# A change to a kernel

A Trainium2 kernel in Tile for eight cores. Each change is traced through the code before it is run; then its result is given, and at the end why.

## The inputs

From the reference program:

~~~python
kernel_name = 'mk_prb_d1_jaxref_r8_ec6bf3'
_drawn_inputs = setup_float32
def setup_float32(seed: int=0):
    np.random.seed(seed)
    _w = jnp.asarray
    def _L0_attn_setup():
        import jax, jax.numpy as jnp
        import numpy as np
        import math
        EMB = 128
        HEADS = 16
        B, S = (2, 256)
        key = jax.random.key(0)
        k_x, k_wq, k_bq, k_wu, k_bu = jax.random.split(key, 5)
        lim = 1.0 / math.sqrt(EMB)
        x = jax.random.normal(k_x, (B, S, EMB), dtype=jnp.float32)
        wq = jax.random.uniform(k_wq, (EMB, EMB), jnp.float32, -lim, lim)
        bq = jax.random.uniform(k_bq, (EMB,), jnp.float32, -lim, lim)
        wu = jax.random.uniform(k_wu, (EMB, EMB), jnp.float32, -lim, lim)
        bu = jax.random.uniform(k_bu, (EMB,), jnp.float32, -lim, lim)
        return {'x': x, 'wq': wq, 'bq': bq, 'wu': wu, 'bu': bu}
    _L0_attn_in = _L0_attn_setup()
    def _L0_ffn_setup():
        import jax, jax.numpy as jnp
        import numpy as np
        D_IN, D_HID = (128, 512)
        def _ternary(key, shape):
            return jax.random.randint(key, shape, -1, 2).astype(jnp.float32)
        def _tlin(x, w, s):
            return jnp.einsum('bsi,oi->bso', x, w) * s
        key = jax.random.key(0)
        ks = jax.random.split(key, 12)
        inv = lambda fan: 1.0 / np.sqrt(fan).astype(np.float32)
        return {'x': jax.random.normal(ks[0], (4, 256, D_IN), dtype=jnp.float32), 'w1_w': _ternary(ks[1], (D_HID, D_IN)), 'w1_s': jax.random.uniform(ks[2], (D_HID,), dtype=jnp.float32) * inv(D_IN), 'w2_w': _ternary(ks[3], (D_HID, D_IN)), 'w2_s': jax.random.uniform(ks[4], (D_HID,), dtype=jnp.float32) * inv(D_IN), 'h1_w': _ternary(ks[5], (D_HID, D_HID)), 'h1_s': jax.random.uniform(ks[6], (D_HID,), dtype=jnp.float32) * inv(D_HID), 'h2_w': _ternary(ks[7], (D_HID, D_HID)), 'h2_s': jax.random.uniform(ks[8], (D_HID,), dtype=jnp.float32) * inv(D_HID), 'w3_w': _ternary(ks[9], (D_IN, D_HID)), 'w3_s': jax.random.uniform(ks[10], (D_IN,), dtype=jnp.float32) * inv(D_HID)}
    _L0_ffn_in = _L0_ffn_setup()
    _d = {'L0_attn_x': _L0_attn_in['x'], 'L0_attn_wq': _L0_attn_in['wq'], 'L0_attn_bq': _L0_attn_in['bq'], 'L0_attn_wu': _L0_attn_in['wu'], 'L0_attn_bu': _L0_attn_in['bu'], 'L0_ffn_w1_w': _L0_ffn_in['w1_w'], 'L0_ffn_w1_s': _L0_ffn_in['w1_s'], 'L0_ffn_w2_w': _L0_ffn_in['w2_w'], 'L0_ffn_w2_s': _L0_ffn_in['w2_s'], 'L0_ffn_h1_w': _L0_ffn_in['h1_w'], 'L0_ffn_h1_s': _L0_ffn_in['h1_s'], 'L0_ffn_h2_w': _L0_ffn_in['h2_w'], 'L0_ffn_h2_s': _L0_ffn_in['h2_s'], 'L0_ffn_w3_w': _L0_ffn_in['w3_w'], 'L0_ffn_w3_s': _L0_ffn_in['w3_s']}
    _x0 = _d['L0_attn_x']
    _d['L0_attn_x'] = jax.random.normal(jax.random.fold_in(jax.random.key(0), 1), (32, 256, 128), dtype=_x0.dtype)
    del _x0
    return _d
def setup_float32(seed=0):
    import zlib
    import numpy as np
    out = dict(_drawn_inputs(seed))
    spreads = {}
    factors = {}
    for name, (base, spread) in spreads.items():
        noise = np.random.default_rng([zlib.crc32(name.encode()), seed]).standard_normal(out[name].shape)
        drawn = base * np.exp(spread * noise) if base else spread * noise
        out[name] = jnp.asarray(drawn.astype(out[name].dtype))
    for name, factor in factors.items():
        out[name] = (out[name] * factor).astype(out[name].dtype)
    return out
def setup_inputs():
    return {k: jnp.asarray(v).astype(jnp.bfloat16) for k, v in setup_float32(0).items()}
~~~

## The kernel

This version passes the check below.

~~~python
from contextlib import ExitStack
from concourse import mybir
from concourse.masks import make_identity
from concourse.replica_groups import get_cc_xor_peer_info
F32 = mybir.dt.float32
BF = mybir.dt.bfloat16
AF = mybir.ActivationFunctionType
OP = mybir.AluOpType
AX = mybir.AxisListType
ET = mybir.EngineType
def input_shard_spec():
    return {"L0_attn_x": (("core_a", "core_b", "hbm"), None, None)}
def kernel(tc, ins, outs):
    with ExitStack() as st:
        _body(tc, ins, outs, st)
def _body(tc, ins, outs, st):
    nc = tc.nc
    out = outs[0]
    x_d = ins["L0_attn_x"]
    sb = st.enter_context(tc.sbuf_pool(name="sb", bufs=1))
    pp = st.enter_context(tc.sbuf_pool(name="pp", bufs=3))
    early = st.enter_context(ExitStack())
    psS = early.enter_context(tc.psum_pool(name="psS", bufs=3))
    psM = early.enter_context(tc.psum_pool(name="psM", bufs=2))
    st.enter_context(tc.manual_schedule(engines={ET.PE, ET.Activation, ET.DVE, ET.SP, ET.Pool}))
    def sbt(name, shape, dt=BF):
        return sb.tile(shape, dt, name=name)
    def big():
        return psS.tile([128, 2, 512], F32, name="S")
    def bank():
        return psM.tile([128, 512], F32, name="M")
    cur = [None]
    evac = []
    def flush():
        for f in evac:
            f()
        evac.clear()
    def slot(first=False):
        if first or cur[0] is None:
            flush()
            cur[0] = bank()
            return cur[0][:, 0:256]
        return cur[0][:, 256:512]
    xs = sbt("xs", [128, 4, 2, 128])
    xv = x_d.rearrange("b (p a) e -> p b a e", a=2)
    nc.sync.dma_start(out=xs[:, 0:2], in_=xv[:, 0:2])
    nc.scalar.dma_start(out=xs[:, 2:4], in_=xv[:, 2:4])
    zz = sbt("zz", [128, 512])
    nc.vector.memset(zz[:], 0.0)
    bq4 = sbt("bq4", [128, 16])
    nc.vector.memset(bq4[:], 0.0)
    eps = sbt("eps", [128, 1], F32)
    nc.vector.memset(eps[:], 1e-5)
    scr = sbt("scr", [128, 2], F32)
    nc.scalar.activation(out=scr[:, 0:1], in_=eps[:], func=AF.Sqrt)
    wqz = sbt("wqz", [128, 16, 32])
    nc.vector.memset(wqz[:], 0.0)
    wqn = sbt("wqn", [128, 128])
    nc.scalar.dma_start(out=wqn[:], in_=ins["L0_attn_wq"][:, :])
    def tload(name, kc, n):
        t = sbt(name + "_t", [128, kc, n])
        for ci in range(kc):
            nc.sync.dma_start_transpose(out=t[:, ci, :], in_=ins[name][:, 128 * ci:128 * ci + 128])
        return t
    def bload(name, n):
        t = sbt(name + "_b", [128, n])
        nc.sync.dma_start(out=t[:], in_=ins[name].rearrange("(o e) -> o e", o=1).to_broadcast([128, n]))
        return t
    w1b = bload("L0_ffn_w1_s", 512)
    w1r = tload("L0_ffn_w1_w", 1, 512)
    w2b = bload("L0_ffn_w2_s", 512)
    w2r = tload("L0_ffn_w2_w", 1, 512)
    h1b = bload("L0_ffn_h1_s", 512)
    h1r = tload("L0_ffn_h1_w", 4, 512)
    bub = bload("L0_attn_bu", 128)
    wun = sbt("wun", [128, 128])
    nc.sync.dma_start(out=wun[:], in_=ins["L0_attn_wu"][:, :])
    h2b = bload("L0_ffn_h2_s", 512)
    h2r = tload("L0_ffn_h2_w", 4, 512)
    s3b = bload("L0_ffn_w3_s", 128)
    w3r = tload("L0_ffn_w3_w", 4, 128)
    ident = sbt("ident", [128, 128])
    make_identity(nc, ident[:])
    I32 = sbt("I32", [128, 4, 8])
    nc.gpsimd.tensor_copy(I32[:], ident[:].rearrange("p (x q) -> p x q", x=4)[:, :, 0:8])
    bqT = ins["L0_attn_bq"].rearrange("(j d) -> d j", d=8)
    for r in range(4):
        nc.gpsimd.dma_start(out=bq4[32 * r:32 * r + 8, :], in_=bqT)
    w1T = sbt("w1T", [128, 1, 512])
    w2T = sbt("w2T", [128, 1, 512])
    h1T = sbt("h1T", [128, 4, 512])
    h2T = sbt("h2T", [128, 4, 512])
    w3T = sbt("w3T", [128, 4, 128])
    def wscale(o, i, b, ci):
        nc.gpsimd.tensor_tensor(out=o[:, ci], in0=i[:, ci], in1=b[:], op=OP.mult)
    wt = big()
    def warm(n):
        for _ in range(n):
            nc.tensor.matmul(wt[:, 0, :], lhsT=zz[:, 0:128], rhs=zz[:], start=True, stop=True, skip_group_check=True)
    st6 = sbt("st6", [128, 8, 6], F32)
    mv = sbt("mv", [128, 8, 2], F32)
    sd = sbt("sd", [128, 8], F32)
    rstd = sbt("rstd", [128, 8], F32)
    xn = sbt("xn", [128, 8, 128])
    xT = sbt("xT", [128, 1024])
    def stats(i):
        nc.vector.bn_stats(out=st6[:, i, :], in_=xs[:, i // 2, i % 2, :])
    def aggr(hf):
        for i in range(4 * hf, 4 * hf + 4):
            nc.vector.bn_aggr(out=mv[:, i, :], in_=st6[:, i, :])
    def rs(hf):
        s4 = slice(4 * hf, 4 * hf + 4)
        nc.vector.reciprocal(out=rstd[:, s4], in_=sd[:, s4])
    def sq(hf):
        s4 = slice(4 * hf, 4 * hf + 4)
        nc.scalar.activation(out=sd[:, s4], in_=mv[:, s4, 1], func=AF.Sqrt, bias=eps[:, 0:1])
    def nrm_v(i):
        nc.vector.tensor_scalar(out=xn[:, i, :], in0=xs[:, i // 2, i % 2, :], scalar1=mv[:, i, 0:1],
                                scalar2=rstd[:, i:i + 1], op0=OP.subtract, op1=OP.mult)
    def nrm_p(i):
        nc.gpsimd.tensor_scalar(out=xn[:, i, :], in0=xs[:, i // 2, i % 2, :], scalar1=mv[:, i, 0:1],
                                scalar2=rstd[:, i:i + 1], op0=OP.subtract, op1=OP.mult)
    def tr_mm(tv, srcs):
        for q, sr in enumerate(srcs):
            nc.tensor.transpose(tv[:, q * 128:q * 128 + 128], sr, ident[:])
    def bf(ap):
        return ap.bitcast(BF)
    xb = bf(big()[:, 0, :])
    xc = bf(bank()[:])
    warm(8)
    tr_mm(xb[:, 0:128], [wqn[:]])
    for i in range(4):
        stats(i)
    aggr(0)
    sq(0)
    for i in range(4, 8):
        stats(i)
    rs(0)
    aggr(1)
    sq(1)
    nc.scalar.activation(out=scr[:, 1:2], in_=eps[:], func=AF.Silu)
    nc.scalar.copy(wqz[:, :, 0:8], xb[:, 0:128].rearrange("p (j d) -> p j d", d=8))
    wscale(w1T, w1r, w1b, 0)
    for i in range(4):
        nrm_v(i)
    rs(1)
    nrm_p(7)
    nrm_v(4)
    warm(3)
    tr_mm(xc[:, 0:512], [xn[:, i, :] for i in range(4)])
    nc.vector.tensor_copy(xT[:, 0:512], xc[:, 0:512])
    nrm_v(5)
    nrm_v(6)
    wscale(w2T, w2r, w2b, 0)
    for ci in range(4):
        wscale(h1T, h1r, h1b, ci)
    Vsb = sbt("Vsb", [128, 16, 2, 4, 9])
    nc.gpsimd.memset(Vsb[:, :, :, :, 8:9], 1.0)
    wur = sbt("wur", [128, 2, 4, 2, 2, 8])
    resid = sbt("resid", [128, 8, 128], F32)
    res2 = sbt("res2", [128, 8, 128], F32)
    ones = sbt("ones", [128, 1])
    nc.gpsimd.memset(ones[:], 1.0)
    def pool_late():
        wv = wun[:].rearrange("e (h b j d) -> e h j b d", h=2, b=4, j=2)
        for h in range(2):
            for jj in range(2):
                nc.gpsimd.tensor_copy(wur[:, jj, :, h], wv[:, h, jj].rearrange("e b (o d) -> e b o d", o=1).to_broadcast([128, 4, 2, 8]))
        nc.gpsimd.tensor_tensor(out=resid[:], in0=xs[:].rearrange("p b a e -> p (b a) e"),
                                in1=bub[:].rearrange("p (o e) -> p o e", o=1).to_broadcast([128, 8, 128]), op=OP.add)
    KX = sbt("KX", [128, 16, 16, 16])
    sil = sbt("sil", [128, 4, 1024])
    hT = sbt("hT", [128, 4, 1024])
    def q_mm(pv, y0, ny, j0, n, late=False):
        for jj in range(n):
            for r in range(4):
                nc.tensor.matmul(pv[32 * r:32 * r + 32, jj].rearrange("k y (a q) -> k y a q", a=2), lhsT=wqz[:, j0 + jj, :],
                                 rhs=xT[:, 256 * r:256 * r + 256].rearrange("k (a y q) -> k y a q", a=2, y=16)[:, y0:y0 + ny],
                                 start=True, stop=True, skip_group_check=True)
        def ev():
            nc.vector.tensor_tensor(out=KX[:, y0:y0 + ny, j0:j0 + n].rearrange("k y j q -> k j y q"), in0=pv,
                                    in1=bq4[:, j0:j0 + n].rearrange("k (j o q) -> k j o q", o=1, q=1).to_broadcast([128, n, ny, 16]), op=OP.add)
        if late:
            evac.append(ev)
        else:
            ev()
    def q_piece(y0):
        q_mm(big()[:].rearrange("k t (j y q) -> k (t j) y q", j=8, y=4), y0, 4, 0, 16)
    def q_late(jq, first=False):
        q_mm(slot(first).rearrange("k (j y q) -> k j y q", j=2, y=8), 8, 8, 2 * jq, 2, True)
    def a_piece(u, ps=None):
        hf, c = u // 4, u % 4
        ps = bank()[:] if ps is None else ps
        cs = slice(512 * hf, 512 * hf + 512)
        nc.tensor.matmul(ps, lhsT=w1T[:, 0, 128 * c:128 * c + 128], rhs=xT[:, cs], start=True, stop=True, skip_group_check=True)
        return lambda: nc.scalar.activation(out=sil[:, c, cs], in_=ps, func=AF.Silu)
    def b_chunk(k):
        cs = slice(256 * k, 256 * k + 256)
        t = big()
        for c in range(4):
            nc.tensor.matmul(t[:, c // 2, 256 * (c % 2):256 * (c % 2) + 256], lhsT=w2T[:, 0, 128 * c:128 * c + 128], rhs=xT[:, cs],
                             start=True, stop=True, skip_group_check=True)
        nc.vector.tensor_tensor(out=hT[:, :, cs], in0=t[:].rearrange("p t (c q) -> p (t c) q", c=2), in1=sil[:, :, cs], op=OP.mult)
    def b_piece(c, k, first=False):
        cs = slice(256 * k, 256 * k + 256)
        ps = slot(first)
        nc.tensor.matmul(ps, lhsT=w2T[:, 0, 128 * c:128 * c + 128], rhs=xT[:, cs], start=True, stop=True, skip_group_check=True)
        def ev():
            nc.vector.tensor_tensor(out=hT[:, c, cs], in0=ps, in1=sil[:, c, cs], op=OP.mult)
        evac.append(ev)
    def v_piece(y4, first=False):
        ps = slot(first)
        for y in range(4):
            for h in range(2):
                o = (2 * y + h) * 32
                nc.tensor.matmul(ps[:, o:o + 32], lhsT=KX[:, y4 + y, 8 * h:8 * h + 8].rearrange("k j q -> k (j q)"),
                                 rhs=I32[:].rearrange("p x i -> p (x i)"), start=True, stop=True, skip_group_check=True)
        def ev():
            nc.vector.tensor_copy(Vsb[:, y4:y4 + 4, :, :, 0:8].rearrange("p y h x i -> p (y h x) i"),
                                  ps.rearrange("p (k i) -> p k i", i=8))
        evac.append(ev)
    SC = 1.0 / (128.0 ** 0.5)
    On = sbt("On", [128, 16, 2, 4, 8])
    OT = sbt("OT", [128, 2, 4, 16, 8])
    rec = sbt("rec", [128, 16, 8], F32)
    okm = sbt("okm", [128, 16, 8])
    pre = sbt("pre", [128, 4, 1024])
    g1 = sbt("g1", [128, 4, 1024])
    g2 = sbt("g2", [128, 4, 1024])
    Ps = {}
    nxt = [None]
    def idle(n, w=512):
        if nxt[0] is None:
            nxt[0] = big()
        for _ in range(n):
            nc.tensor.matmul(nxt[0][:, 0, 0:w], lhsT=zz[:, 0:128], rhs=zz[:, 0:w], start=True, stop=True, skip_group_check=True)
    def fill(y):
        Ss = [nxt[0] if nxt[0] is not None else big(), big()]
        nxt[0] = None
        for h in range(2):
            for r in range(4):
                nc.tensor.matmul(Ss[r // 2][:, r % 2, 256 * h:256 * h + 256],
                                 lhsT=KX[32 * r:32 * r + 32, y, 8 * h:8 * h + 8].rearrange("k j q -> k (j q)"),
                                 rhs=KX[32 * r:32 * r + 32, y].rearrange("k j q -> k (j q)"), start=True, stop=True, skip_group_check=True)
        P = pp.tile([128, 4, 2, 256], BF, name="P")
        Ps[y] = (P, Ss)
    def expo(y, rp):
        P, Ss = Ps[y]
        nc.scalar.activation(out=P[:, 2 * rp:2 * rp + 2].rearrange("p r h q -> p (r h q)"), in_=Ss[rp][:].rearrange("p r q -> p (r q)"),
                             func=AF.Exp, scale=SC)
    Oe = sbt("Oe", [128, 16, 72], F32)
    def av_mm(po, P, y):
        pov = po.rearrange("p (k i) -> p k i", i=9)
        for r in range(4):
            for hq in range(2):
                for h in range(2):
                    nc.tensor.matmul(pov[:, 4 * (r // 2) + 2 * hq + r % 2, :], lhsT=P[:, r, h, 128 * hq:128 * hq + 128],
                                     rhs=Vsb[:, y, h, r, :], start=h == 0, stop=h == 1, skip_group_check=True)
    def av(y):
        P, _ = Ps[y]
        flush()
        cur[0] = bank()
        av_mm(cur[0][:, 0:72], P, y)
        def ev():
            nc.vector.tensor_copy(Oe[:, y, :], cur[0][:, 0:72])
        evac.append(ev)
    def norm_a(y0, n, eng):
        pk = Oe[:, y0:y0 + n].rearrange("p y (k i) -> p (y k) i", i=9)
        rk = rec[:, y0:y0 + n].rearrange("p y k -> p (y k)")
        nc.vector.reciprocal(out=rk, in_=pk[:, :, 8])
        nc.vector.tensor_scalar(out=okm[:, y0:y0 + n].rearrange("p y k -> p (y k)"), in0=pk[:, :, 8], scalar1=1e30, scalar2=None, op0=OP.is_le)
        eng.tensor_tensor(out=On[:, y0:y0 + n].rearrange("p y h x d -> p (y h x) d"), in0=pk[:, :, 0:8],
                          in1=rk.rearrange("p (k o) -> p k o", o=1).to_broadcast([128, 8 * n, 8]), op=OP.mult)
    def norm_b(y0, n):
        for xh in range(2):
            nc.vector.transpose(out=OT[:, xh, :, y0:y0 + n].rearrange("p k y q -> p y k q"),
                                in_=On[:, y0:y0 + n, xh].rearrange("p y x d -> p y (x d)"))
    def h1_piece(k, co, first=False):
        cs = slice(256 * k, 256 * k + 256)
        ps = slot(first)
        for ci in range(4):
            nc.tensor.matmul(ps, lhsT=h1T[:, ci, 128 * co:128 * co + 128], rhs=hT[:, ci, cs], start=ci == 0, stop=ci == 3, skip_group_check=True)
        def ev():
            nc.vector.tensor_copy(pre[:, co, cs], ps)
        evac.append(ev)
    WUZ = sbt("WUZ", [128, 2, 2, 128])
    mx = sbt("mx", [128, 2], F32)
    wuT = sbt("wuT", [128, 2, 128])
    def wu_tr(first=False):
        ps = slot(first)
        for k in range(2):
            nc.tensor.matmul(ps[:, k * 128:k * 128 + 128], lhsT=wur[:, k].rearrange("e b h x d -> e (b h x d)"), rhs=ident[:],
                             start=True, stop=True, skip_group_check=True)
        def ev():
            nc.vector.tensor_copy(wuT[:], ps.rearrange("p (k e) -> p k e", k=2))
            for xq in range(2):
                nc.gpsimd.tensor_scalar(out=WUZ[:, :, xq, :], in0=wuT[:], scalar1=mx[:, xq:xq + 1], scalar2=None, op0=OP.mult)
        evac.append(ev)
    def wu_mm(As):
        for a, A in enumerate(As):
            for xh in range(2):
                for k in range(2):
                    nc.tensor.matmul(A[:, 256 * xh:256 * xh + 256], lhsT=OT[:, xh, 2 * k + a].rearrange("p y q -> p (y q)"),
                                     rhs=WUZ[:, k].rearrange("p x e -> p (x e)"), start=k == 0, stop=k == 1, skip_group_check=True)
            nc.vector.tensor_tensor(out=res2[:, a::2], in0=A[:].rearrange("p (x e) -> p x e", x=4), in1=resid[:, a::2], op=OP.add)
    a_piece(0)()
    warm(1)
    tr_mm(xb[:, 512:1024], [xn[:, i, :] for i in range(4, 8)])
    nc.vector.tensor_copy(xT[:, 512:1024], xb[:, 512:1024])
    a_piece(1)()
    ab = big()
    acts = [a_piece(2, ab[:, 0, :]), a_piece(3, ab[:, 1, :])]
    for f in acts:
        f()
    q_piece(0)
    a_piece(4)()
    q_piece(4)
    a_piece(5)()
    b_chunk(0)
    a_piece(6)()
    b_chunk(1)
    a_piece(7)()
    idle(2)
    fill(0)
    nc.vector.tensor_reduce(out=mx[:], in_=ident[:].rearrange("p (b x d) -> p x b d", b=8, x=2), axis=AX.XY, op=OP.add)
    L = lambda f, *a: (lambda first: f(*a, first))
    H = [L(h1_piece, n // 4, n % 4) for n in range(16)]
    B = [L(b_piece, n % 4, n // 4) for n in range(16)]
    Q = [L(q_late, n) for n in range(8)]
    V = [L(v_piece, 4 * k) for k in range(4)]
    jobs = [[V[0], H[0], H[1]], [H[2], Q[0]], [Q[1], Q[2], V[1]], [H[3], Q[3]], [H[4], Q[4]], [H[5], Q[5]], [Q[6], Q[7], B[8]],
            [H[6], V[2], B[9]], [H[7], B[10], B[11]], [H[8], V[3]], [H[9], B[12], B[13]], [H[10], B[14], B[15]], [H[11], wu_tr],
            [H[12]], [], []]
    def run_jobs(js):
        for i, j in enumerate(js):
            j(i % 2 == 1)
    JD = [0, 1, 1, 1, 1, 1, 1, 2, 2, 1, 1, 1, 1, 1, 2, 2]
    for y in range(16):
        expo(y, 0)
        expo(y, 1)
        if y == 0:
            cur[0] = bank()
            run_jobs(jobs[y])
            flush()
        if y + 1 < 16:
            idle(JD[y])
            fill(y + 1)
        if y:
            av(y - 1)
            run_jobs(jobs[y])
            flush()
        if y and y % 4 == 0:
            norm_a(y - 4, 4, nc.gpsimd)
            pool_late() if y == 4 else None
        elif 4 < y < 11:
            i = (0, 1, 2, None, 3, 4)[y - 5]
            if i is not None and i < 4:
                wscale(h2T, h2r, h2b, i)
            elif i == 4:
                for ci in range(4):
                    wscale(w3T, w3r, s3b, ci)
        if y > 4 and y % 4 == 2:
            norm_b(y - 6, 4)
    H[13](True)
    H[14](False)
    av(15)
    H[15](False)
    flush()
    norm_a(12, 4, nc.vector)
    norm_b(12, 4)
    early.close()
    psH = st.enter_context(tc.psum_pool(name="psH", bufs=3, reuse_waits="tile"))
    psY = st.enter_context(tc.psum_pool(name="psY", bufs=5, reuse_waits="tile"))
    def ybank():
        return psY.tile([128, 512], F32, name="Y")
    def cols(t, u):
        if u < 6:
            return t[:, :, 128 * u:128 * u + 128]
        return t[:, :, 768:1024].rearrange("p c (a q) -> p c a q", a=2)[:, :, :, 64 * (u - 6):64 * (u - 6) + 64]
    def gelu1(c0, n):
        nc.scalar.activation(out=g1[:, :, c0:c0 + n], in_=pre[:, :, c0:c0 + n], func=AF.Gelu)
    for c0, n in ((0, 128), (128, 128), (256, 256), (512, 256), (768, 256)):
        gelu1(c0, n)
    Hs = {}
    Ys = {}
    def h2_mm(u):
        H = Hs[u] = psH.tile([128, 512], F32, name="H")
        rhs = cols(g1, u)
        for co in range(4):
            for ci in range(4):
                o = H[:, 128 * co:128 * co + 128]
                nc.tensor.matmul(o if u < 6 else o.rearrange("p (a q) -> p a q", a=2), lhsT=h2T[:, ci, 128 * co:128 * co + 128], rhs=rhs[:, ci],
                                 start=ci == 0, stop=ci == 3, skip_group_check=True)
        iv = H[:].rearrange("p (c q) -> p c q", c=4) if u < 6 else H[:].rearrange("p (c a q) -> p c a q", c=4, a=2)
        nc.scalar.activation(out=cols(g2, u), in_=iv, func=AF.Gelu)
    def fin(k):
        Y = ybank()
        if k < 3:
            Ys[k] = Y[:, 0:256].rearrange("p (a e) -> p a e", a=2)
            lts = [cols(g2, 2 * k + a) for a in range(2)]
        else:
            q = 64 * (k - 3)
            Ys[k] = Y[q:q + 64, 0:256].rearrange("p (a e) -> p a e", a=2)
            lts = [cols(g2, k + 3)[:, :, a] for a in range(2)]
        for a in range(2):
            for ci in range(4):
                nc.tensor.matmul(Ys[k][:, a], lhsT=lts[a][:, ci], rhs=w3T[:, ci, :], start=ci == 0, stop=ci == 3, skip_group_check=True)
    sok = sbt("sok", [1, 1], F32)
    bad = sbt("bad", [1, 1], mybir.dt.int32)
    h2_mm(0)
    h2_mm(1)
    h2_mm(2)
    okp = ybank()
    nc.tensor.matmul(okp[0:1, 0:128], lhsT=ones[:], rhs=okm[:].rearrange("p y k -> p (y k)"), start=True, stop=True, skip_group_check=True)
    nc.vector.tensor_reduce(out=sok[:], in_=okp[0:1, 0:128], axis=AX.X, op=OP.min)
    nc.vector.tensor_scalar(out=bad[:], in0=sok[:], scalar1=127.5, scalar2=None, op0=OP.is_lt)
    wu_mm((ybank(), ybank()))
    h2_mm(3)
    fin(0)
    h2_mm(4)
    h2_mm(5)
    fin(1)
    h2_mm(6)
    fin(2)
    h2_mm(7)
    fin(3)
    fin(4)
    mrow = sbt("mrow", [128, 4, 2], F32)
    PF = sbt("PF", [128, 4, 2, 256])
    PT = sbt("PT", [128, 4, 2, 256])
    def exact():
        Z = [Hs[5], Hs[6], Hs[7]]
        for y in range(16):
            for r in range(4):
                S = Z[r % 3][:].rearrange("p (h q) -> p h q", h=2)
                m = mrow[:, r]
                for h in range(2):
                    nc.tensor.matmul(S[:, h], lhsT=KX[32 * r:32 * r + 32, y, 8 * h:8 * h + 8].rearrange("k j q -> k (j q)"),
                                     rhs=KX[32 * r:32 * r + 32, y].rearrange("k j q -> k (j q)"), start=True, stop=True, skip_group_check=True)
                nc.vector.tensor_reduce(out=m, in_=S, axis=AX.X, op=OP.max)
                nc.vector.tensor_scalar(out=m, in0=m, scalar1=-SC, scalar2=None, op0=OP.mult)
                for h in range(2):
                    nc.scalar.activation(out=PF[:, r, h], in_=S[:, h], func=AF.Exp, scale=SC, bias=m[:, h:h + 1])
            for t in range(2):
                tv = bf(Z[t][:])
                for r in range(2):
                    for hk in range(2):
                        for hq in range(2):
                            o = 512 * r + 256 * hk + 128 * hq
                            nc.tensor.transpose(tv[:, o:o + 128], PF[:, 2 * t + r, hq, 128 * hk:128 * hk + 128], ident[:])
                nc.vector.tensor_copy(PT[:, 2 * t:2 * t + 2].rearrange("p r h q -> p (r h q)"), tv)
            av_mm(Z[2][:, 0:72], PT, y)
            nc.vector.tensor_copy(Oe[:, y, :], Z[2][:, 0:72])
        norm_a(0, 16, nc.vector)
        norm_b(0, 16)
        wu_mm(Z[0:2])
    evs = [sbt("ev%d" % k, [128, 8, 256]) for k in range(4)]
    for e in evs:
        nc.gpsimd.memset(e[:, 1:8], 0.0)
    parts = [(0, 0, 128), (1, 0, 128), (2, 0, 128), (3, 0, 64), (3, 64, 64)]
    evk = [evs[b][q:q + n] for b, q, n in parts]
    ov = out.rearrange("(R b) (p a) e -> p R b (a e)", R=8, a=2)
    with tc.collective(replica_groups=[list(range(8))], shared_outs=[e[:] for e in evs], sems=5) as cc:
        cc.wait_entry_barrier(synchronizes=[e[:] for e in evs])
        unsafe = nc.values_load(bad[0:1, 0:1], min_val=0, max_val=1)
        with tc.If(unsafe > 0):
            exact()
        for k, (b, q, n) in enumerate(parts):
            nc.vector.tensor_tensor(out=evk[k][:, 0, :].rearrange("p (a e) -> p a e", a=2), in0=Ys[k], in1=res2[q:q + n, 2 * b:2 * b + 2], op=OP.add)
        for arm in tc.SwitchCoreId([ET.Pool, ET.SP], n=128):
            r = arm.logical % 8
            for k, (b, q, n) in enumerate(parts):
                if r == 0:
                    peers = [get_cc_xor_peer_info(arm.logical ^ i, i) for i in range(1, 8)]
                    cc.wait_inc(cc.sems[k], sum(bin(p.peer_dma_mask).count("1") for p in peers), acquire=[evk[k]])
                    nc.sync.dma_start(out=ov[q:q + n, :, b, :], in_=evk[k])
                else:
                    p = get_cc_xor_peer_info(arm.logical, r)
                    cc.remote_dma(evk[k][:, r, :], evk[k][:, 0, :], remote_sem=cc.sems[k], pid=p.peer_pid,
                                  routing_id=p.peer_routing_id, dma_engine_mask=p.peer_dma_mask)
~~~

## The check

Each version is built for the chip and then run in the instruction-level simulator with its race detector on. The run must end, and the outputs must be finite and agree with the reference within bounds. A version can fail by a data race, a semaphore race, a deadlock, NaN or inf, wrong values, a read of memory that it has not written, or a refusal by the build. The simulator fills memory that was never written with NaN and refuses most reads of bytes that still belong to an earlier tile. Tile gives a tile its slot at its first write; tiles of one tag take their slots in the order in which the code first writes them, while other ready work may be reordered; a deadlock over slots is found when the kernel is built.

## Change 1, to the kernel above

~~~diff
--- before.py
+++ after.py
@@ -29,18 +29,23 @@
         return psS.tile([128, 2, 512], F32, name="S")
     def bank():
         return psM.tile([128, 512], F32, name="M")
-    cur = [None]
+    cur = [None, 2]
     evac = []
     def flush():
         for f in evac:
             f()
         evac.clear()
-    def slot(first=False):
-        if first or cur[0] is None:
+        cur[1] = 2
+    def slot():
+        if cur[1] == 2:
             flush()
-            cur[0] = bank()
+            cur[:] = bank(), 1
             return cur[0][:, 0:256]
+        cur[1] = 2
         return cur[0][:, 256:512]
+    def full():
+        flush()
+        return bank()
     xs = sbt("xs", [128, 4, 2, 128])
     xv = x_d.rearrange("b (p a) e -> p b a e", a=2)
     nc.sync.dma_start(out=xs[:, 0:2], in_=xv[:, 0:2])
@@ -125,21 +130,30 @@
             nc.tensor.transpose(tv[:, q * 128:q * 128 + 128], sr, ident[:])
     def bf(ap):
         return ap.bitcast(BF)
+    wqt = bf(wt[:, 1, :])[:, 0:128]
     xb = bf(big()[:, 0, :])
     xc = bf(bank()[:])
-    warm(8)
-    tr_mm(xb[:, 0:128], [wqn[:]])
+    Vsb = sbt("Vsb", [128, 16, 2, 4, 9])
+    wur = sbt("wur", [128, 2, 4, 2, 2, 8])
+    resid = sbt("resid", [128, 8, 128], F32)
+    res2 = sbt("res2", [128, 8, 128], F32)
+    ones = sbt("ones", [128, 1])
+    On = sbt("On", [128, 16, 4, 2, 2, 8])
+    nc.gpsimd.memset(Vsb[:, :, :, :, 8:9], 1.0)
+    nc.gpsimd.memset(ones[:], 1.0)
+    warm(7)
+    tr_mm(wqt, [wqn[:]])
     for i in range(4):
         stats(i)
     aggr(0)
     sq(0)
+    nc.scalar.copy(wqz[:, :, 0:8], wqt.rearrange("p (j d) -> p j d", d=8))
     for i in range(4, 8):
         stats(i)
     rs(0)
     aggr(1)
     sq(1)
-    nc.scalar.activation(out=scr[:, 1:2], in_=eps[:], func=AF.Silu)
-    nc.scalar.copy(wqz[:, :, 0:8], xb[:, 0:128].rearrange("p (j d) -> p j d", d=8))
+    nc.scalar.activation(out=scr[:, 1:2], in_=eps[:], func=AF.Exp)
     wscale(w1T, w1r, w1b, 0)
     for i in range(4):
         nrm_v(i)
@@ -154,62 +168,50 @@
     wscale(w2T, w2r, w2b, 0)
     for ci in range(4):
         wscale(h1T, h1r, h1b, ci)
-    Vsb = sbt("Vsb", [128, 16, 2, 4, 9])
-    nc.gpsimd.memset(Vsb[:, :, :, :, 8:9], 1.0)
-    wur = sbt("wur", [128, 2, 4, 2, 2, 8])
-    resid = sbt("resid", [128, 8, 128], F32)
-    res2 = sbt("res2", [128, 8, 128], F32)
-    ones = sbt("ones", [128, 1])
-    nc.gpsimd.memset(ones[:], 1.0)
+    nc.gpsimd.memset(On[:, :, :, 1], 0.0)
     def pool_late():
         wv = wun[:].rearrange("e (h b j d) -> e h j b d", h=2, b=4, j=2)
         for h in range(2):
             for jj in range(2):
-                nc.gpsimd.tensor_copy(wur[:, jj, :, h], wv[:, h, jj].rearrange("e b (o d) -> e b o d", o=1).to_broadcast([128, 4, 2, 8]))
+                nc.gpsimd.tensor_copy(wur[:, jj, :, :, h], wv[:, h, jj].rearrange("e b (o d) -> e b o d", o=1).to_broadcast([128, 4, 2, 8]))
         nc.gpsimd.tensor_tensor(out=resid[:], in0=xs[:].rearrange("p b a e -> p (b a) e"),
                                 in1=bub[:].rearrange("p (o e) -> p o e", o=1).to_broadcast([128, 8, 128]), op=OP.add)
     KX = sbt("KX", [128, 16, 16, 16])
     sil = sbt("sil", [128, 4, 1024])
     hT = sbt("hT", [128, 4, 1024])
-    def q_mm(pv, y0, ny, j0, n, late=False):
+    def q_mm(pv, y0, j0, n):
         for jj in range(n):
             for r in range(4):
                 nc.tensor.matmul(pv[32 * r:32 * r + 32, jj].rearrange("k y (a q) -> k y a q", a=2), lhsT=wqz[:, j0 + jj, :],
-                                 rhs=xT[:, 256 * r:256 * r + 256].rearrange("k (a y q) -> k y a q", a=2, y=16)[:, y0:y0 + ny],
+                                 rhs=xT[:, 64 * y0:64 * y0 + 256].rearrange("k (a y r q) -> k r y a q", a=2, y=4, r=4)[:, r],
                                  start=True, stop=True, skip_group_check=True)
-        def ev():
-            nc.vector.tensor_tensor(out=KX[:, y0:y0 + ny, j0:j0 + n].rearrange("k y j q -> k j y q"), in0=pv,
-                                    in1=bq4[:, j0:j0 + n].rearrange("k (j o q) -> k j o q", o=1, q=1).to_broadcast([128, n, ny, 16]), op=OP.add)
-        if late:
-            evac.append(ev)
-        else:
-            ev()
-    def q_piece(y0):
-        q_mm(big()[:].rearrange("k t (j y q) -> k (t j) y q", j=8, y=4), y0, 4, 0, 16)
-    def q_late(jq, first=False):
-        q_mm(slot(first).rearrange("k (j y q) -> k j y q", j=2, y=8), 8, 8, 2 * jq, 2, True)
-    def a_piece(u, ps=None):
-        hf, c = u // 4, u % 4
-        ps = bank()[:] if ps is None else ps
-        cs = slice(512 * hf, 512 * hf + 512)
-        nc.tensor.matmul(ps, lhsT=w1T[:, 0, 128 * c:128 * c + 128], rhs=xT[:, cs], start=True, stop=True, skip_group_check=True)
-        return lambda: nc.scalar.activation(out=sil[:, c, cs], in_=ps, func=AF.Silu)
-    def b_chunk(k):
+    def q_ev(pv, y0, ya, ny, j0, n):
+        nc.vector.tensor_tensor(out=KX[:, y0 + ya:y0 + ya + ny, j0:j0 + n].rearrange("k y j q -> k j y q"), in0=pv[:, :, ya:ya + ny],
+                                in1=bq4[:, j0:j0 + n].rearrange("k (j o q) -> k j o q", o=1, q=1).to_broadcast([128, n, ny, 16]), op=OP.add)
+    def q_pair(k, jh):
+        pv = full()[:].rearrange("k (j y q) -> k j y q", j=8, y=4)
+        q_mm(pv, 4 * k, 8 * jh, 8)
+        evac.append(lambda: q_ev(pv, 4 * k, 0, 4, 8 * jh, 8))
+    th = [sbt("th%d" % i, [128, 512], F32) for i in range(4)]
+    def a_mm(u, ps):
+        nc.tensor.matmul(ps, lhsT=w1T[:, 0, 128 * (u % 4):128 * (u % 4) + 128], rhs=xT[:, 512 * (u // 4):512 * (u // 4) + 512],
+                         start=True, stop=True, skip_group_check=True)
+    def a_act(u, ps):
+        nc.scalar.activation(out=th[u % 4][:], in_=ps, func=AF.Tanh, scale=0.5)
+    def a_ev(u, ps):
+        nc.vector.scalar_tensor_tensor(out=sil[:, u % 4, 512 * (u // 4):512 * (u // 4) + 512], in0=th[u % 4][:], scalar=1.0, in1=ps,
+                                       op0=OP.add, op1=OP.mult)
+    def b_pair(k, h):
         cs = slice(256 * k, 256 * k + 256)
-        t = big()
-        for c in range(4):
-            nc.tensor.matmul(t[:, c // 2, 256 * (c % 2):256 * (c % 2) + 256], lhsT=w2T[:, 0, 128 * c:128 * c + 128], rhs=xT[:, cs],
+        ps = full()
+        for i in range(2):
+            c = 2 * h + i
+            nc.tensor.matmul(ps[:, 256 * i:256 * i + 256], lhsT=w2T[:, 0, 128 * c:128 * c + 128], rhs=xT[:, cs],
                              start=True, stop=True, skip_group_check=True)
-        nc.vector.tensor_tensor(out=hT[:, :, cs], in0=t[:].rearrange("p t (c q) -> p (t c) q", c=2), in1=sil[:, :, cs], op=OP.mult)
-    def b_piece(c, k, first=False):
-        cs = slice(256 * k, 256 * k + 256)
-        ps = slot(first)
-        nc.tensor.matmul(ps, lhsT=w2T[:, 0, 128 * c:128 * c + 128], rhs=xT[:, cs], start=True, stop=True, skip_group_check=True)
-        def ev():
-            nc.vector.tensor_tensor(out=hT[:, c, cs], in0=ps, in1=sil[:, c, cs], op=OP.mult)
-        evac.append(ev)
-    def v_piece(y4, first=False):
-        ps = slot(first)
+        evac.append(lambda: nc.vector.tensor_tensor(out=hT[:, 2 * h:2 * h + 2, cs], in0=ps[:].rearrange("p (c q) -> p c q", c=2),
+                                                    in1=sil[:, 2 * h:2 * h + 2, cs], op=OP.mult))
+    def v_piece(y4):
+        ps = slot()
         for y in range(4):
             for h in range(2):
                 o = (2 * y + h) * 32
@@ -220,8 +222,7 @@
                                   ps.rearrange("p (k i) -> p k i", i=8))
         evac.append(ev)
     SC = 1.0 / (128.0 ** 0.5)
-    On = sbt("On", [128, 16, 2, 4, 8])
-    OT = sbt("OT", [128, 2, 4, 16, 8])
+    OT = sbt("OT", [128, 4, 16, 4, 8])
     rec = sbt("rec", [128, 16, 8], F32)
     okm = sbt("okm", [128, 16, 8])
     pre = sbt("pre", [128, 4, 1024])
@@ -254,101 +255,118 @@
         for r in range(4):
             for hq in range(2):
                 for h in range(2):
-                    nc.tensor.matmul(pov[:, 4 * (r // 2) + 2 * hq + r % 2, :], lhsT=P[:, r, h, 128 * hq:128 * hq + 128],
+                    nc.tensor.matmul(pov[:, 2 * r + hq, :], lhsT=P[:, r, h, 128 * hq:128 * hq + 128],
                                      rhs=Vsb[:, y, h, r, :], start=h == 0, stop=h == 1, skip_group_check=True)
     def av(y):
         P, _ = Ps[y]
-        flush()
-        cur[0] = bank()
-        av_mm(cur[0][:, 0:72], P, y)
-        def ev():
-            nc.vector.tensor_copy(Oe[:, y, :], cur[0][:, 0:72])
-        evac.append(ev)
+        ps = slot()
+        av_mm(ps[:, 0:72], P, y)
+        evac.append(lambda: nc.vector.tensor_copy(Oe[:, y, :], ps[:, 0:72]))
     def norm_a(y0, n, eng):
-        pk = Oe[:, y0:y0 + n].rearrange("p y (k i) -> p (y k) i", i=9)
-        rk = rec[:, y0:y0 + n].rearrange("p y k -> p (y k)")
-        nc.vector.reciprocal(out=rk, in_=pk[:, :, 8])
-        nc.vector.tensor_scalar(out=okm[:, y0:y0 + n].rearrange("p y k -> p (y k)"), in0=pk[:, :, 8], scalar1=1e30, scalar2=None, op0=OP.is_le)
-        eng.tensor_tensor(out=On[:, y0:y0 + n].rearrange("p y h x d -> p (y h x) d"), in0=pk[:, :, 0:8],
-                          in1=rk.rearrange("p (k o) -> p k o", o=1).to_broadcast([128, 8 * n, 8]), op=OP.mult)
+        pk = Oe[:, y0:y0 + n].rearrange("p y (s h i) -> p (y s) h i", s=4, h=2)
+        rk = rec[:, y0:y0 + n].rearrange("p y (s h) -> p (y s) h", s=4)
+        nc.vector.reciprocal(out=rk, in_=pk[:, :, :, 8])
+        nc.vector.tensor_scalar(out=okm[:, y0:y0 + n].rearrange("p y (s h) -> p (y s) h", s=4), in0=pk[:, :, :, 8],
+                                scalar1=1e30, scalar2=None, op0=OP.is_le)
+        eng.tensor_tensor(out=On[:, y0:y0 + n, :, 0].rearrange("p y s h d -> p (y s) h d"), in0=pk[:, :, :, 0:8],
+                          in1=rk.rearrange("p s (h o) -> p s h o", o=1).to_broadcast([128, 4 * n, 2, 8]), op=OP.mult)
     def norm_b(y0, n):
-        for xh in range(2):
-            nc.vector.transpose(out=OT[:, xh, :, y0:y0 + n].rearrange("p k y q -> p y k q"),
-                                in_=On[:, y0:y0 + n, xh].rearrange("p y x d -> p y (x d)"))
-    def h1_piece(k, co, first=False):
+        nc.vector.transpose(out=OT[:, :, y0:y0 + n].rearrange("p k y r q -> p (y r) k q"),
+                            in_=On[:, y0:y0 + n].rearrange("p y r z h d -> p (y r) (z h d)"))
+    def h1_mm(ps, k, co):
         cs = slice(256 * k, 256 * k + 256)
-        ps = slot(first)
         for ci in range(4):
             nc.tensor.matmul(ps, lhsT=h1T[:, ci, 128 * co:128 * co + 128], rhs=hT[:, ci, cs], start=ci == 0, stop=ci == 3, skip_group_check=True)
-        def ev():
-            nc.vector.tensor_copy(pre[:, co, cs], ps)
-        evac.append(ev)
-    WUZ = sbt("WUZ", [128, 2, 2, 128])
-    mx = sbt("mx", [128, 2], F32)
+    def h1_piece(k, co):
+        ps = slot()
+        h1_mm(ps, k, co)
+        evac.append(lambda: nc.vector.tensor_copy(pre[:, co, 256 * k:256 * k + 256], ps))
+    def h1_pair(k, h):
+        ps = full()
+        for i in range(2):
+            h1_mm(ps[:, 256 * i:256 * i + 256], k, 2 * h + i)
+        evac.append(lambda: nc.vector.tensor_copy(pre[:, 2 * h:2 * h + 2, 256 * k:256 * k + 256], ps[:].rearrange("p (c q) -> p c q", c=2)))
     wuT = sbt("wuT", [128, 2, 128])
-    def wu_tr(first=False):
-        ps = slot(first)
+    def wu_tr():
+        ps = slot()
         for k in range(2):
-            nc.tensor.matmul(ps[:, k * 128:k * 128 + 128], lhsT=wur[:, k].rearrange("e b h x d -> e (b h x d)"), rhs=ident[:],
+            nc.tensor.matmul(ps[:, k * 128:k * 128 + 128], lhsT=wur[:, k].rearrange("e b z h d -> e (b z h d)"), rhs=ident[:],
                              start=True, stop=True, skip_group_check=True)
-        def ev():
-            nc.vector.tensor_copy(wuT[:], ps.rearrange("p (k e) -> p k e", k=2))
-            for xq in range(2):
-                nc.gpsimd.tensor_scalar(out=WUZ[:, :, xq, :], in0=wuT[:], scalar1=mx[:, xq:xq + 1], scalar2=None, op0=OP.mult)
-        evac.append(ev)
-    def wu_mm(As):
-        for a, A in enumerate(As):
-            for xh in range(2):
-                for k in range(2):
-                    nc.tensor.matmul(A[:, 256 * xh:256 * xh + 256], lhsT=OT[:, xh, 2 * k + a].rearrange("p y q -> p (y q)"),
-                                     rhs=WUZ[:, k].rearrange("p x e -> p (x e)"), start=k == 0, stop=k == 1, skip_group_check=True)
-            nc.vector.tensor_tensor(out=res2[:, a::2], in0=A[:].rearrange("p (x e) -> p x e", x=4), in1=resid[:, a::2], op=OP.add)
-    a_piece(0)()
-    warm(1)
+        evac.append(lambda: nc.vector.tensor_copy(wuT[:], ps.rearrange("p (k e) -> p k e", k=2)))
+    def wu_mm(k, ps):
+        for a in range(2):
+            for jj in range(2):
+                nc.tensor.matmul(ps[:, 128 * a:128 * a + 128], lhsT=OT[:, 2 * jj + a, 4 * k:4 * k + 4].rearrange("p y r q -> p (y r q)"),
+                                 rhs=wuT[:, jj, :], start=jj == 0, stop=jj == 1, skip_group_check=True)
+        return lambda: nc.vector.tensor_tensor(out=res2[:, 2 * k:2 * k + 2], in0=ps.rearrange("p (a e) -> p a e", a=2),
+                                               in1=resid[:, 2 * k:2 * k + 2], op=OP.add)
+    def wu_piece(k):
+        evac.append(wu_mm(k, slot()))
+    aps = [bank()[:]]
+    a_mm(0, aps[0])
+    a_act(0, aps[0])
+    tq = big()
+    q0 = tq[:].rearrange("k t (j y q) -> k (t j) y q", j=8, y=4)
+    q_mm(q0, 0, 0, 16)
     tr_mm(xb[:, 512:1024], [xn[:, i, :] for i in range(4, 8)])
+    q_ev(q0, 0, 0, 2, 0, 16)
+    aps.append(bank()[:])
+    ab = big()
+    aps += [ab[:, 0, :], ab[:, 1, :]]
+    for u in (1, 2, 3):
+        a_mm(u, aps[u])
+        a_act(u, aps[u])
     nc.vector.tensor_copy(xT[:, 512:1024], xb[:, 512:1024])
-    a_piece(1)()
-    ab = big()
-    acts = [a_piece(2, ab[:, 0, :]), a_piece(3, ab[:, 1, :])]
-    for f in acts:
-        f()
-    q_piece(0)
-    a_piece(4)()
-    q_piece(4)
-    a_piece(5)()
-    b_chunk(0)
-    a_piece(6)()
-    b_chunk(1)
-    a_piece(7)()
-    idle(2)
+    q_ev(q0, 0, 2, 2, 0, 16)
+    for u in (2, 3, 0, 1):
+        a_ev(u, aps[u])
     fill(0)
-    nc.vector.tensor_reduce(out=mx[:], in_=ident[:].rearrange("p (b x d) -> p x b d", b=8, x=2), axis=AX.XY, op=OP.add)
-    L = lambda f, *a: (lambda first: f(*a, first))
+    L = lambda f, *a: (lambda: f(*a))
     H = [L(h1_piece, n // 4, n % 4) for n in range(16)]
-    B = [L(b_piece, n % 4, n // 4) for n in range(16)]
-    Q = [L(q_late, n) for n in range(8)]
+    HH = [L(h1_pair, n // 2, n % 2) for n in range(8)]
+    BB = [L(b_pair, n // 2, n % 2) for n in range(8)]
+    QQ = [L(q_pair, n // 2, n % 2) for n in range(8)]
     V = [L(v_piece, 4 * k) for k in range(4)]
-    jobs = [[V[0], H[0], H[1]], [H[2], Q[0]], [Q[1], Q[2], V[1]], [H[3], Q[3]], [H[4], Q[4]], [H[5], Q[5]], [Q[6], Q[7], B[8]],
-            [H[6], V[2], B[9]], [H[7], B[10], B[11]], [H[8], V[3]], [H[9], B[12], B[13]], [H[10], B[14], B[15]], [H[11], wu_tr],
-            [H[12]], [], []]
-    def run_jobs(js):
-        for i, j in enumerate(js):
-            j(i % 2 == 1)
-    JD = [0, 1, 1, 1, 1, 1, 1, 2, 2, 1, 1, 1, 1, 1, 2, 2]
+    W = [L(wu_piece, k) for k in range(4)]
+    jobs = [[V[0], BB[0], BB[1]],
+            [QQ[2], BB[2]],
+            [QQ[3], BB[3]],
+            [H[0], HH[1]],
+            [H[1], V[1]],
+            [H[4], QQ[4]],
+            [H[5], QQ[5]],
+            [H[6], BB[4]],
+            [V[2], H[7], BB[5]],
+            [H[8], QQ[6]],
+            [H[9], QQ[7]],
+            [H[10], BB[6]],
+            [V[3], H[11], BB[7]],
+            [H[12], wu_tr, W[0]],
+            [H[13], W[1]],
+            [W[2]]]
+    A = {2: 4, 3: 5, 4: 6, 5: 7}
+    JD = [1, 1, 0, 0, 0, 0, 0, 0, 0, 0, 0, 0, 0, 0, 1, 2]
     for y in range(16):
         expo(y, 0)
         expo(y, 1)
         if y == 0:
-            cur[0] = bank()
-            run_jobs(jobs[y])
+            for j in jobs[0]:
+                j()
             flush()
         if y + 1 < 16:
             idle(JD[y])
             fill(y + 1)
+        if y in A:
+            pa = full()[:]
+            a_mm(A[y], pa)
+            a_act(A[y], pa)
         if y:
             av(y - 1)
-            run_jobs(jobs[y])
+            for j in jobs[y]:
+                j()
             flush()
+        if y in A:
+            a_ev(A[y], pa)
         if y and y % 4 == 0:
             norm_a(y - 4, 4, nc.gpsimd)
             pool_late() if y == 4 else None
@@ -361,10 +379,9 @@
                     wscale(w3T, w3r, s3b, ci)
         if y > 4 and y % 4 == 2:
             norm_b(y - 6, 4)
-    H[13](True)
-    H[14](False)
     av(15)
-    H[15](False)
+    H[14]()
+    H[15]()
     flush()
     norm_a(12, 4, nc.vector)
     norm_b(12, 4)
@@ -378,7 +395,7 @@
             return t[:, :, 128 * u:128 * u + 128]
         return t[:, :, 768:1024].rearrange("p c (a q) -> p c a q", a=2)[:, :, :, 64 * (u - 6):64 * (u - 6) + 64]
     def gelu1(c0, n):
-        nc.scalar.activation(out=g1[:, :, c0:c0 + n], in_=pre[:, :, c0:c0 + n], func=AF.Gelu)
+        nc.scalar.activation(out=g1[:, :, c0:c0 + n], in_=pre[:, :, c0:c0 + n], func=AF.Gelu, scale=0.5)
     for c0, n in ((0, 128), (128, 128), (256, 256), (512, 256), (768, 256)):
         gelu1(c0, n)
     Hs = {}
@@ -414,7 +431,7 @@
     nc.tensor.matmul(okp[0:1, 0:128], lhsT=ones[:], rhs=okm[:].rearrange("p y k -> p (y k)"), start=True, stop=True, skip_group_check=True)
     nc.vector.tensor_reduce(out=sok[:], in_=okp[0:1, 0:128], axis=AX.X, op=OP.min)
     nc.vector.tensor_scalar(out=bad[:], in0=sok[:], scalar1=127.5, scalar2=None, op0=OP.is_lt)
-    wu_mm((ybank(), ybank()))
+    wu_mm(3, ybank()[:, 0:256])()
     h2_mm(3)
     fin(0)
     h2_mm(4)
@@ -453,7 +470,8 @@
             nc.vector.tensor_copy(Oe[:, y, :], Z[2][:, 0:72])
         norm_a(0, 16, nc.vector)
         norm_b(0, 16)
-        wu_mm(Z[0:2])
+        for k in range(4):
+            wu_mm(k, Z[k % 2][:, 0:256])()
     evs = [sbt("ev%d" % k, [128, 8, 256]) for k in range(4)]
     for e in evs:
         nc.gpsimd.memset(e[:, 1:8], 0.0)
~~~

### Trace

1. Hunks in order.
- H1: `cur` gains a half counter; `slot()` alternates halves of a psM bank; `flush()` resets it; `full()` takes a whole bank.
- H2: `wqt` moves to `wt[:, 1, :]`; the SBUF allocations move up; `On` becomes [128,16,4,2,2,8]; the preload is Exp.
- H3: memset of `On[:, :, :, 1]`; new `wur` index; `q_mm` reads xT as "(a y r q)"; Silu becomes Tanh plus `scalar_tensor_tensor`; `b_pair`, `q_pair`.
- H4: `OT` becomes [128,4,16,4,8].
- H5: `av_mm` index `2*r+hq`; new `norm_a`, `norm_b`, `h1_pair`, `wu_mm`; `WUZ` and `mx` are removed; new prologue and job table.
- H6 to H9: tail order, Gelu `scale=0.5`, `wu_mm(3, …)`, the loop in `exact`.

2. Slots of psS (tag S, 3 slots) by first write. `wt` is first (warm), then `tq` (`q_mm`). `xb` comes third, since it is now first written by `tr_mm(xb[:, 512:1024], …)` after `q_mm`. `ab` is fourth and takes `wt`'s slot; `wt`'s last reader is the early `scalar.copy`. In `fill(0)`, Ss0 needs `xb` (reader: the xT copy), and Ss1 needs `tq` (readers `q_ev`). All these DVE reads precede `fill(0)` and wait on no later PE instruction. `idle(1)` at y=0 needs `ab`, freed by `a_ev(2)` and `a_ev(3)`. Is creation order (wt, xb, tq) against write order (wt, tq, xb) a problem? Slots are given at first write, and three are free, so no cycle arises.

3. Slots of psM (2). `xc`, then `aps[0]`, then `aps[1]` reuses `xc` after the xT[0:512] copy. At y=0, V[0] reuses `aps[0]` after `a_ev(0)`. BB[0] calls `full()`, which flushes the V evacuation and reuses `aps[1]` after `a_ev(1)`. BB[1] reuses V's bank after its flushed copy.

4. A trips, y=2: `pa = full()` is bank A. `av(1)` calls `slot()` with `cur[1] == 2` and takes bank B, half 0. `QQ[3]` calls `full()`, which flushes the av copy and needs a third tile. `pa` is still live, because `a_ev(4, pa)` is written only after the jobs. B is released by the av copy, so QQ[3] can take B's slot. BB[3] flushes `q_ev` and again can take B. Does the slot have to be A's? If so, the QQ[3] matmuls wait on `a_ev`, which on DVE sits behind `q_ev`, which waits on those matmuls: a cycle. The scheduler allocates from a free pool, which gives B. The later `psH`/`psY` pools pass `reuse_waits="tile"` and psM does not; what that option changes is not printed. On the printed lines one slot rotates while `pa` is held.

5. y=3: pa in one slot; av(2) in half 0 and H[0] in half 1 of the other; HH[1] flushes both, then reuses it. y=4: av(3) and H[1] share a bank; V[1] sees `cur[1] == 2`, flushes and reuses it. y=5: av(4), H[4], then QQ[4] after a flush. Each evacuation is emitted before the reuse. The tail runs av(15) and H[14] in one bank, H[15] in a new one. Within a shared bank the av groups finish (h=0,1 consecutive) before the next `start`, so cleared bits harm nothing (the Trainium skill, PSUM — Partial Sum Buffer: `first_mm` clears bits, not data). `av`'s closure now binds `ps`.

6. Producer before consumer.
- KX y 0–3 from the prologue (`q_ev` ya=0 and ya=2). KX 4–7 at y=1,2 (fill(4) at y=3; V[1] at 4). KX 8–11 at y=5,6 (fill(8) at 7). KX 12–15 at y=9,10 (fill(12) at 11).
- `q_mm` with y0=0 reads xT[0:256]; k=2,3 read 512:1024, copied earlier.
- V[1], V[2], V[3] at y=4,8,12 come before av(4), av(8), av(12) at y=5,9,13.
- sil: BB[4] (c 0,1; columns 512:768) at y=7 follows `a_ev(4..7)` at y=2..5.
- hT: k=1 at y=1,2; k=2 at y=7,8, H[8] at 9; k=3 at y=11,12, H[12] at 13.
- pre: H0, H1, HH[1] (co 2,3), H4–H15 cover everything.
- `th[u%4]` is rewritten after its `a_ev`, a tracked dependency.
- W[0] at y=13 needs OT y 0–3 (`norm_b` at 6), W[1] at 14 needs y 4–7 (at 10), W[2] at 15 needs y 8–11 (end of trip 14). `wu_tr` at y=13 sits in a new bank (av(12), H[12] fill one), and W[0] takes half 1 of the same bank: `slot()` does not flush there.

7. That last point: y=13 starts with `cur[1] == 2`. av(12) takes half 0 (state 1). H[12] takes half 1 (state 2). `wu_tr` flushes, takes a new bank, half 0 (state 1), and appends `nc.vector.tensor_copy(wuT[:], …)` to `evac`. W[0] is `evac.append(wu_mm(k, slot()))`: `slot()` finds `cur[1] == 1`, sets 2 and returns half 1 without a flush. `wu_mm` then emits matmuls with `rhs=wuT[:, jj, :]` at once. The copy into `wuT` is emitted only by the `flush()` after the jobs. No other line writes `wuT`. So in program order the W[0] matmuls read `wuT` before its first write, and the copy is ordered after them as a write-after-read. Tile gives the slot at first write, so this read touches a tile with no written bytes. This is certain on every schedule.

8. How it surfaces. In the passing code `wu_mm` ran after the loop, well after the flush. Now the four matmuls of W[0] read unwritten SBUF. The builder may object to a read of a tile never written, but no printed line shows such a check. In the simulator the read is of memory never written; if it were let through, NaN would reach `res2[:, 0:2]` and the output of batch 0.

9. Remaining places, briefly.
- Silu: x·(tanh(x/2)+1) equals 2·silu(x); h1 is linear, and `scale=0.5` in `gelu1` undoes the factor.
- `scalar_tensor_tensor` has one PSUM input (`ps`), which is legal; `th` is SBUF fp32.
- `On[:, :, :, 1]` is zeroed before `norm_b`, so the transposed 32-wide blocks (z h d) are fully written. `wur[:, jj, :, :, h]` has shape [4,2,8] and covers both h and z.
- `OT[:, 2*jj+a, 4k:4k+4]` merges to 4·4·8 = 128 columns.
- `wqt` is in bank 1 of `wt` while `warm` writes bank 0.
- `q_ev` output keeps three free dims.
- SBUF grows by 8 KiB (`th`) plus about 3 KiB, small.

10. Weighing. A slot cycle around `pa` (step 4) is possible only if psM rotates strictly, and it would stop the build first; the free-pool allocation argues against it. The read of `wuT` in W[0] at y=13 before its deferred copy (step 7) is certain. The forecast is a read of memory never written, with a deadlock at build as the second candidate.

Verdict before the run: it reads memory that it has not written, or goes out of bounds (chance of passing: 3 in 100).

### Result

The version read memory that it had not written, or went out of bounds.

~~~text
concourse.bass_interp.WorkerFailure: Worker process crashed during simulation: 1 (exit code 1), 2 (exit code 1), 3 (exit code 1), 4 (exit code 1), 5 (exit code 1), 6 (exit code 1), 7 (exit code 1), 8 (exit code 1)
Worker 1 raised RuntimeError: Attempt to read data for sbuf tensor wuT_256 (id: 58) accessed memory that's uninitialized
(The other workers' errors are in this exception's `raised`, and on stderr.)
~~~

## Trying a fix

Step 7 found it: `wuT_256` in the message of worker 1 is the tile `wuT`, read by the matmuls of `W[0]` at y=13 before its deferred copy. The repair is to put a piece that flushes between `wu_tr` and `W[0]`; `H[12]` can be that piece.

~~~diff
--- before.py
+++ after.py
@@ -342,5 +342,5 @@
             [H[10], BB[6]],
             [V[3], H[11], BB[7]],
-            [H[12], wu_tr, W[0]],
+            [wu_tr, H[12], W[0]],
             [H[13], W[1]],
             [W[2]]]
~~~

av(12) and wu_tr now share one bank. H[12] finds the counter at 2, flushes the copy into wuT, and takes the next bank; W[0] takes its second half. The trip still uses two psM tiles, and wur and hT are ready long before. W[1] and W[2] come later. The remaining risk is wrong values from the new OT and wur layout, whose indices agree when followed through, or a race that the crash hid. Chance of passing: 89 in 100.

The patched version passed the check.

The pass confirms that H[12] between `wu_tr` and `W[0]` is enough; the patched version was not run on a chip. This cures the fault and drops nothing of the change, though it rests on the order of the jobs: the `slot()` call of `H[12]` flushes the copy before the matmuls of `W[0]` are emitted. "wur and hT are ready long before" is false for `hT`: BB[7] writes the last part that H[12] reads at y=12, one trip earlier. The printed result does not show whether the run entered `exact()`.

## Why change 1 failed

The deciding rule comes from the code: a deferred evacuation exists only once `flush()` has run, so a read emitted earlier has no writer to wait for. In the kernel before the change `wu_mm` ran after the loop, behind later flushes.

A chip would be harmed too (not run): W[0] would multiply stale SBUF bytes into `res2[:, 0:2]`, unless `exact()` ran and recomputed it.

The trace in hindsight. Step 7 decided it, by the real cause.

Step 4 rested on unprinted allocator behaviour. The result settles it: the build found no cycle, and the patched version keeps the `pa` lines unchanged. Step 8's doubt is settled too: the build accepted the read and the simulator refused it.

To carry over. When a change moves a consumer into a job list whose PSUM evacuations are queued as closures, follow the slot counter trip by trip and confirm that a `flush()` is emitted between the job that queues the write and the first job that reads the tile.
